# Gate-row broadcast through DRAM split into per-batch transfers, with the matching semaphores and Vector-engine copies

A Trainium2 kernel in raw Bass, reviewed for correctness before it was run.

## The reference

~~~python
import numpy as np
import jax
import jax.numpy as jnp
def _softmax(x, axis=-1):
    return jax.nn.softmax(x, axis=axis)
def _gelu(x):
    return jax.nn.gelu(x, approximate=True)
def _silu(x):
    return jax.nn.silu(x)
def _sigmoid(x):
    return jax.nn.sigmoid(x)
def _layernorm(x, axis=-1, eps=1e-05):
    m = jnp.mean(x, axis=axis, keepdims=True)
    v = jnp.var(x, axis=axis, keepdims=True)
    return (x - m) / jnp.sqrt(v + eps)
def _scatter_add(tgt, idx, src, axis=0):
    return tgt.at[idx].add(src)
def _segment_sum(src, seg, n):
    return jax.ops.segment_sum(src, seg, n)
kernel_name = 'mk_xattn_ffn_d1_seqx_r2_94af1f'
def setup_inputs(seed: int=0):
    np.random.seed(seed)
    _w = jnp.asarray
    def _rec_inputs():
        import jax
        import jax.numpy as jnp
        _rk = jax.random.key(seed)
        x = -0.0002928 + 1 * jax.random.normal(jax.random.fold_in(_rk, 1), (4, 1024, 512), jnp.float32)
        _lenS = 1024 - jax.random.randint(jax.random.fold_in(_rk, 7), (4,), 0, max(1, 1024 // 4) + 1, jnp.int32)
        _lenS2 = 1024 - jax.random.randint(jax.random.fold_in(_rk, 8), (4,), 0, max(1, 1024 // 4) + 1, jnp.int32)
        _ctx_1024P = jax.random.normal(jax.random.fold_in(_rk, 11), (4, 16, 512), jnp.float32)
        _ctx_1024c = jax.random.dirichlet(jax.random.fold_in(_rk, 511), 0.3 * jnp.ones((16,), jnp.float32), (4, 1024))
        _ctx_1024t = jnp.einsum('bsk,bkd->bsd', _ctx_1024c, _ctx_1024P)
        _ctx_1024t = _ctx_1024t * jax.lax.rsqrt(jnp.mean(jnp.square(_ctx_1024t)) + 1e-12) * 0.953939
        ctx_1024 = -1.39393e-06 + 0.999914 * (_ctx_1024t + 0.3 * jax.random.normal(jax.random.fold_in(_rk, 611), (4, 1024, 512), jnp.float32))
        return (x, ctx_1024)
    x, ctx_1024 = _rec_inputs()
    def _L0_xattn_setup():
        import jax, jax.numpy as jnp
        import numpy as np
        EPS_BACKEND = 1e-06
        NORM_EPS = 1e-06
        NUM_HEADS = 4
        def _mlstm_forward(q, k, v, ig_kernel, ig_bias, fg_kernel, fg_bias, outnorm_weight):
            B, S, E = q.shape
            NH = ig_bias.shape[0]
            DH = E // NH
            gate_input = jnp.concatenate([q, k, v], axis=-1)
            igate = gate_input @ ig_kernel + ig_bias
            fgate = gate_input @ fg_kernel + fg_bias
            qh = q.reshape(B, S, NH, DH).transpose(0, 2, 1, 3)
            kh = k.reshape(B, S, NH, DH).transpose(0, 2, 1, 3)
            vh = v.reshape(B, S, NH, DH).transpose(0, 2, 1, 3)
            ig = igate.transpose(0, 2, 1)
            fg = fgate.transpose(0, 2, 1)
            log_fg = jax.nn.log_sigmoid(fg)
            cums = jnp.concatenate([jnp.zeros((B, NH, 1), log_fg.dtype), jnp.cumsum(log_fg, axis=-1)], axis=-1)
            fg_mat = cums[..., :, None] - cums[..., None, :]
            mask = jnp.tril(jnp.ones((S + 1, S + 1), bool))
            fg_mat = jnp.where(mask, fg_mat, -jnp.inf)[..., 1:, 1:]
            log_D = fg_mat + ig[..., None, :]
            max_log_D = jnp.max(log_D, axis=-1, keepdims=True)
            D = jnp.exp(log_D - max_log_D)
            qk = jnp.einsum('bnsd,bntd->bnst', qh, kh) / jnp.sqrt(jnp.float32(DH))
            C = qk * D
            normalizer = jnp.maximum(jnp.abs(C.sum(-1, keepdims=True)), jnp.exp(-max_log_D))
            h = jnp.einsum('bnst,bntd->bnsd', C / (normalizer + EPS_BACKEND), vh)
            h = h.transpose(0, 2, 1, 3)
            mean = h.mean(-1, keepdims=True)
            var = h.var(-1, keepdims=True)
            hn = (h - mean) * jax.lax.rsqrt(var + NORM_EPS) * outnorm_weight
            return hn.reshape(B, S, E)
        key = jax.random.key(seed)
        ks = jax.random.split(key, 8)
        B, S, E, NH = (2, 1024, 512, NUM_HEADS)
        DH = E // NH
        q = jax.random.normal(ks[0], (B, S, E), jnp.float32)
        k = jax.random.normal(ks[1], (B, S, E), jnp.float32)
        v = jax.random.normal(ks[2], (B, S, E), jnp.float32)
        ig_kernel = jax.random.normal(ks[3], (3 * E, NH), jnp.float32) * 0.02
        fg_kernel = jax.random.normal(ks[4], (3 * E, NH), jnp.float32) * 0.02
        ig_bias = jax.random.normal(ks[5], (NH,), jnp.float32) * 0.1
        fg_bias = jnp.linspace(3.0, 6.0, NH, dtype=jnp.float32)
        outnorm_weight = jnp.ones((NH, DH), jnp.float32)
        return {'q': q, 'k': k, 'v': v, 'ig_kernel': ig_kernel, 'ig_bias': ig_bias, 'fg_kernel': fg_kernel, 'fg_bias': fg_bias, 'outnorm_weight': outnorm_weight}
    _L0_xattn_all = _L0_xattn_setup()
    _L0_xattn_in = {k: v for k, v in _L0_xattn_all.items() if k in ('ig_kernel', 'ig_bias', 'fg_kernel', 'fg_bias', 'outnorm_weight')}
    del _L0_xattn_all
    def _L0_ffn_setup():
        import jax, jax.numpy as jnp
        import numpy as np
        HIDDEN = 512
        INNER = 2048
        def _weight_quant(w):
            scale = 1.0 / jnp.clip(jnp.mean(jnp.abs(w)), 1e-05)
            wq = jnp.clip(jnp.round(w * scale), -1.0, 1.0) / scale
            return w + jax.lax.stop_gradient(wq - w)
        def _act_quant(x):
            scale = 127.0 / jnp.clip(jnp.max(jnp.abs(x), axis=-1, keepdims=True), 1e-05)
            xq = jnp.clip(jnp.round(x * scale), -128.0, 127.0) / scale
            return x + jax.lax.stop_gradient(xq - x)
        def _bitlinear(x, w):
            return jnp.einsum('bsi,oi->bso', _act_quant(x), _weight_quant(w))
        key = jax.random.key(seed)
        k0, k1, k2, k3 = jax.random.split(key, 4)
        x = jax.random.normal(k0, (4, 1024, HIDDEN), dtype=jnp.float32)
        w_gate = jax.random.normal(k1, (INNER, HIDDEN), dtype=jnp.float32) / np.sqrt(HIDDEN)
        w_up = jax.random.normal(k2, (INNER, HIDDEN), dtype=jnp.float32) / np.sqrt(HIDDEN)
        w_down = jax.random.normal(k3, (HIDDEN, INNER), dtype=jnp.float32) / np.sqrt(INNER)
        return {'x': x, 'w_gate': w_gate, 'w_up': w_up, 'w_down': w_down}
    _L0_ffn_all = _L0_ffn_setup()
    _L0_ffn_in = {k: v for k, v in _L0_ffn_all.items() if k in ('w_gate', 'w_up', 'w_down')}
    del _L0_ffn_all
    return {'x': x, 'ctx_1024': ctx_1024, 'L0_xattn_ig_kernel': _L0_xattn_in['ig_kernel'], 'L0_xattn_ig_bias': _L0_xattn_in['ig_bias'], 'L0_xattn_fg_kernel': _L0_xattn_in['fg_kernel'], 'L0_xattn_fg_bias': _L0_xattn_in['fg_bias'], 'L0_xattn_outnorm_weight': _L0_xattn_in['outnorm_weight'], 'L0_ffn_w_gate': _L0_ffn_in['w_gate'], 'L0_ffn_w_up': _L0_ffn_in['w_up'], 'L0_ffn_w_down': _L0_ffn_in['w_down']}
def reference(x, ctx_1024, L0_xattn_ig_kernel, L0_xattn_ig_bias, L0_xattn_fg_kernel, L0_xattn_fg_bias, L0_xattn_outnorm_weight, L0_ffn_w_gate, L0_ffn_w_up, L0_ffn_w_down):
    import jax
    import jax.numpy as jnp
    def _L0_xattn_ref(q, k, v, ig_kernel, ig_bias, fg_kernel, fg_bias, outnorm_weight):
        import jax, jax.numpy as jnp
        import numpy as np
        EPS_BACKEND = 1e-06
        NORM_EPS = 1e-06
        NUM_HEADS = 4
        def _mlstm_forward(q, k, v, ig_kernel, ig_bias, fg_kernel, fg_bias, outnorm_weight):
            B, S, E = q.shape
            NH = ig_bias.shape[0]
            DH = E // NH
            gate_input = jnp.concatenate([q, k, v], axis=-1)
            igate = gate_input @ ig_kernel + ig_bias
            fgate = gate_input @ fg_kernel + fg_bias
            qh = q.reshape(B, S, NH, DH).transpose(0, 2, 1, 3)
            kh = k.reshape(B, S, NH, DH).transpose(0, 2, 1, 3)
            vh = v.reshape(B, S, NH, DH).transpose(0, 2, 1, 3)
            ig = igate.transpose(0, 2, 1)
            fg = fgate.transpose(0, 2, 1)
            log_fg = jax.nn.log_sigmoid(fg)
            cums = jnp.concatenate([jnp.zeros((B, NH, 1), log_fg.dtype), jnp.cumsum(log_fg, axis=-1)], axis=-1)
            fg_mat = cums[..., :, None] - cums[..., None, :]
            mask = jnp.tril(jnp.ones((S + 1, S + 1), bool))
            fg_mat = jnp.where(mask, fg_mat, -jnp.inf)[..., 1:, 1:]
            log_D = fg_mat + ig[..., None, :]
            max_log_D = jnp.max(log_D, axis=-1, keepdims=True)
            D = jnp.exp(log_D - max_log_D)
            qk = jnp.einsum('bnsd,bntd->bnst', qh, kh) / jnp.sqrt(jnp.float32(DH))
            C = qk * D
            normalizer = jnp.maximum(jnp.abs(C.sum(-1, keepdims=True)), jnp.exp(-max_log_D))
            h = jnp.einsum('bnst,bntd->bnsd', C / (normalizer + EPS_BACKEND), vh)
            h = h.transpose(0, 2, 1, 3)
            mean = h.mean(-1, keepdims=True)
            var = h.var(-1, keepdims=True)
            hn = (h - mean) * jax.lax.rsqrt(var + NORM_EPS) * outnorm_weight
            return hn.reshape(B, S, E)
        return _mlstm_forward(q, k, v, ig_kernel, ig_bias, fg_kernel, fg_bias, outnorm_weight)
    def _L0_ffn_ref(x, w_gate, w_up, w_down):
        import jax, jax.numpy as jnp
        import numpy as np
        HIDDEN = 512
        INNER = 2048
        def _weight_quant(w):
            scale = 1.0 / jnp.clip(jnp.mean(jnp.abs(w)), 1e-05)
            wq = jnp.clip(jnp.round(w * scale), -1.0, 1.0) / scale
            return w + jax.lax.stop_gradient(wq - w)
        def _act_quant(x):
            scale = 127.0 / jnp.clip(jnp.max(jnp.abs(x), axis=-1, keepdims=True), 1e-05)
            xq = jnp.clip(jnp.round(x * scale), -128.0, 127.0) / scale
            return x + jax.lax.stop_gradient(xq - x)
        def _bitlinear(x, w):
            return jnp.einsum('bsi,oi->bso', _act_quant(x), _weight_quant(w))
        gate = jax.nn.silu(_bitlinear(x, w_gate))
        up = _bitlinear(x, w_up)
        return _bitlinear(gate * up, w_down)
    x = x + _L0_xattn_ref(_layernorm(x, axis=-1), ctx_1024, ctx_1024, L0_xattn_ig_kernel, L0_xattn_ig_bias, L0_xattn_fg_kernel, L0_xattn_fg_bias, L0_xattn_outnorm_weight)
    x = x + _L0_ffn_ref(_layernorm(x, axis=-1), L0_ffn_w_gate, L0_ffn_w_up, L0_ffn_w_down)
    return x
_drawn_inputs = setup_inputs
def setup_inputs(seed=0):
    import zlib
    import numpy as np
    out = dict(_drawn_inputs(seed))
    spreads = {'L0_xattn_outnorm_weight': (1.0, 0.2)}
    factors = {}
    for name, (base, spread) in spreads.items():
        noise = np.random.default_rng([zlib.crc32(name.encode()), seed]).standard_normal(out[name].shape)
        drawn = base * np.exp(spread * noise) if base else spread * noise
        out[name] = jnp.asarray(drawn.astype(out[name].dtype))
    for name, factor in factors.items():
        out[name] = (out[name] * factor).astype(out[name].dtype)
    return out
~~~

## The kernel before

This version passed the check below.

Parts that the change does not touch are left out, as marked.

~~~python
from contextlib import ExitStack
import concourse.bass as bass
from concourse import mybir
F32 = mybir.dt.float32
BF16 = mybir.dt.bfloat16
I16 = mybir.dt.int16
ALU = mybir.AluOpType
ACT = mybir.ActivationFunctionType
AX_X = mybir.AxisListType.X
P = 128
B = 4
NH = 4
DH = 128
E = NH * DH
S = 1024
NG = S // P
BH = B * NH
INNER = 2048
KC = E // P
JB = INNER // 512
JT = INNER // P
GW = P + 8
VW = DH + 1
QSCALE = float(DH) ** -0.5
ROUND_OFFSET = 16384.0
MAGIC = 12582912.0 + ROUND_OFFSET
LN_EPS = 1e-5
NORM_EPS = 1e-6
QUANT_MIN = 1e-5
FULL, FULL_END = 2, NG - 1
NEVER = 1e30
LOWEST = -3e38
TP_ORDER = [
# ... lines 34 to 37 left out
AT_ORDER = [
# ... lines 39 to 47 left out
CREDIT = {"h_done": 2, "o_done": 8, "dn_done": 2, "ht_done": 4}
def program(nc, x, ctx, ctx_t, gate_w, gate_b, norm_w, w_gate, w_up, w_down, rows_dram, out):
    with ExitStack() as stack:
        def sb(name, shape, dt=F32):
            return stack.enter_context(nc.sbuf_tensor(name, shape, dt))
        def psum(name, shape, dt=F32):
            return stack.enter_context(nc.psum_tensor(name, shape, dt))
        def sem(name):
            return stack.enter_context(nc.semaphore(name))
        GU = psum("GU", [P, 4, 512])
        TPB = psum("TPB", [P, 512])
        ACC = psum("ACC", [P, 512])
        ACC1 = ACC[:, :].rearrange("p (k n) -> p k n", k=1)
        AT = psum("AT", [P, 2, 512])
# ... lines 62 to 89 left out
        bc_rows = sb("bc_rows", [BH, 2, P])
        cols = sb("cols", [P, 3, BH])
        bc = sb("bc", [P, BH, 2, P])
        decay = sb("decay", [P, BH])
        floor_n = sb("floor_n", [P, BH])
        CT = sb("CT", [P, BH, P])
        gate_raw = CT[:, 0, 0:3 * KC * 8].rearrange("p (a c k) -> p a c k", a=3, c=KC)
# ... lines 97 to 99 left out
        st_a = sb("st_a", [P, B, 6])
        mv_a = sb("mv_a", [P, B, 2])
        va = sb("va", [P, B])
        ra = sb("ra", [P, B])
        work = sb("work", [P, 2, E])
        st_b = sb("st_b", [P, NH, 6])
        mv_b = sb("mv_b", [P, 2, NH, 2])
        sum_abs = sb("sum_abs", [P, 2, NH])
        den = sb("den", [P, 2, NH])
        pb = sb("pb", [P, 6, NH])
        st_2 = sb("st_2", [P, 6])
        mv_2 = sb("mv_2", [P, 2])
        v2 = sb("v2", [P, 1])
        r2 = sb("r2", [P, 1])
        q2 = sb("q2", [P, 4])
        xs = sb("xs", [P, B])
        cgu = sb("cgu", [P, B, 2])
        xqT = sb("xqT", [P, B, E], BF16)
        amax = sb("amax", [P, 5])
        hs = sb("hs", [P, 2])
        dq = sb("dq", [P, 2])
        WQ = sb("WQ", [P, 3, KC * INNER], BF16)
        WG = WQ[:, 0, :].rearrange("p (c n) -> p c n", c=KC)
        WU = WQ[:, 1, :].rearrange("p (c n) -> p c n", c=KC)
        WD = WQ[:, 2, :].rearrange("p (j n) -> p j n", j=JT)
        FF = sb("FF", [P, KC * INNER])
        h = FF[:, 0:2 * INNER].rearrange("p (r n) -> p r n", r=2)
        sg = FF[:, 4096:5120].rearrange("p (r n) -> p r n", r=2)
        o = FF[:, 5120:6144].rearrange("p (r n) -> p r n", r=2)
        hT = FF[:, 6144:8192].bitcast(BF16).rearrange("p (r n) -> p r n", r=2)
        stage = [WQ[:, 1:3, :].rearrange("p m n -> p (m n)").bitcast(F32), FF[:, :], FF[:, :]]
        asum = sb("asum", [P, 3, 4])
        mw = sb("mw", [P, 3])
        w_factor = sb("w_factor", [P, 3])
        mw127 = sb("mw127", [P, 3])
        x_in = [sem(f"x_in{b}") for b in range(B)]
        v_in = [sem(f"v_in{b}") for b in range(B)]
        k_in = sem("k_in")
        const_in = sem("const_in")
        w_in = [sem(f"w_in{i}") for i in range(12)]
        rows_out = sem("rows_out")
        bc_in = sem("bc_in")
        o_out = [sem(f"o_out{r}") for r in range(2)]
        pool_const = sem("pool_const")
        dve_const = sem("dve_const")
        astat = sem("astat")
        arstd = sem("arstd")
        xn_ready = sem("xn_ready")
        xn_T = sem("xn_T")
        tp_out = sem("tp_out")
        at_out = sem("at_out")
        sg_done = sem("sg_done")
        sc_ready = sem("sc_ready")
        gates_ready = sem("gates_ready")
        rows_T = sem("rows_T")
        nabs_done = sem("nabs_done")
        soft_exp = sem("soft_exp")
        ln_done = sem("ln_done")
        m_done = sem("m_done")
        rows_done = sem("rows_done")
        cols_ready = sem("cols_ready")
        arg_done = sem("arg_done")
        exp_done = sem("exp_done")
        ct_ready = sem("ct_ready")
        qw_ready = sem("qw_ready")
        ku_ready = sem("ku_ready")
        num_done = sem("num_done")
        abs_done = sem("abs_done")
        bstat = sem("bstat")
        brstd = sem("brstd")
        st_mm = sem("st_mm")
        st_done = sem("st_done")
        st_faded = sem("st_faded")
        x1_ready = sem("x1_ready")
        stat2 = sem("stat2")
        rstd2 = sem("rstd2")
        xs_ready = sem("xs_ready")
        xq_ready = sem("xq_ready")
        xq_T = sem("xq_T")
        g_done = sem("g_done")
        u_done = sem("u_done")
        silu_done = sem("silu_done")
        h_done = sem("h_done")
# ... lines 183 to 212 left out
                return self.n
        block = stack.enter_context(nc.Block())
        @block.sync
        def _(sp):
            def load_x(g, b):
                if absent(g):
                    return
                slot, row = g % 3, g * P
                if not isinstance(g, int):
                    slot, row = sp.snap(slot), sp.snap(row)
                n = g * 4 + b
                astat_at, o_done_at = values(sp, n - 3, past("o_done", -12) + n)
                if live(astat_at):
                    sp.wait_ge(astat, astat_at)
                    sp.sem_inc(sp_turn, 1)
                if live(n - 11):
                    sp.wait_ge(o_done, o_done_at)
                sp.sem_inc(sp_turn, 1)
                sp.dma_start(xin[:, bass.ds(slot, 1), b, :], x[b, bass.ds(row, P), :]).then_inc(x_in[b], 16)
            def load_k(g):
                if absent(g):
                    return
                row = g * P
                if not isinstance(g, int):
                    row = sp.snap(row)
                if live(g * 4):
                    sp.wait_ge(sg_done, g * 4)
                sp.sem_inc(sp_turn, 1)
                sp.dma_start(kT[:, :, :, :].rearrange("p b h t -> p (b h t)"),
                             ctx_t[bass.ds(row, P), :]).then_inc(k_in, 16)
            def load_v(g, b):
                if absent(g):
                    return
                row = g * P
                if not isinstance(g, int):
                    row = sp.snap(row)
                if live((g - 1) * 4 + (b + 1)):
                    sp.wait_ge(st_mm, (g - 1) * 4 + (b + 1))
                sp.sem_inc(sp_turn, 1)
                sp.dma_start(vext[:, b, :, 0:DH],
                             ctx[b, bass.ds(row, P), :].rearrange("t (h d) -> t h d", h=NH)).then_inc(v_in[b], 16)
            def spread_rows(g):
                if absent(g):
                    return
                rows_out_at, ct_ready_at = values(sp, (g + 1) * 16, g * 4)
                sp.wait_ge(rows_out, rows_out_at)
                sp.sem_inc(sp_turn, 1)
                if live(ct_ready_at):
                    sp.wait_ge(ct_ready, ct_ready_at)
                    sp.sem_inc(sp_turn, 1)
                    sp.wait_ge(qw_ready, ct_ready_at)
                sp.sem_inc(sp_turn, 1)
                sp.dma_start(bc[:, :, :, :].rearrange("p r k t -> p (r k t)"),
                             rows_dram.rearrange("r n -> (r n)").partition_broadcast(P)).then_inc(bc_in, 16)
            def store(g, b):
                if absent(g):
                    return
                row = g * P
                if not isinstance(g, int):
                    row = sp.snap(row)
                sp.wait_ge(o_done, past("o_done", 0) + (g * 4 + b))
                sp.sem_inc(sp_turn, 1)
                sp.dma_start(out[b, bass.ds(row, P), :], o[:, b % 2, :]).then_inc(o_out[b % 2], 16)
            def load_quarter(m, src, c):
                if m == 2:
                    sp.wait_ge(w_ready, 4 + c + 1)
                    sp.sem_inc(sp_turn, 1)
                sp.dma_start(stage[m][:, 2048 * c:2048 * (c + 1)], src[:, c, :]).then_inc(w_in[4 * m + c], 16)
            def load_weights(m, src):
                for c in range(4):
                    load_quarter(m, src, c)
            def iteration(it):
                step = it if isinstance(it, int) else None
                oldest, former, now, coming = it - 2, it - 1, it, it + 1
                load_x(coming, 0)
                if step == 1:
                    load_quarter(2, w_down, 0)
                    load_quarter(2, w_down, 1)
                    load_quarter(2, w_down, 2)
                    load_quarter(2, w_down, 3)
                load_v(now, 0)
                if step == 0:
                    load_weights(1, w_up)
                load_x(coming, 1)
                load_k(coming)
                load_x(coming, 2)
                store(oldest, 1)
                load_v(now, 1)
                spread_rows(now)
                load_x(coming, 3)
                store(oldest, 2)
                load_v(now, 2)
                if step == -1:
                    load_weights(0, w_gate)
                load_v(now, 3)
                store(oldest, 3)
                store(former, 0)
            for it in range(-1, FULL):
                iteration(it)
            with sp.Fori(FULL, FULL_END) as it:
                iteration(it)
            for it in range(FULL_END, NG + 2):
                iteration(it)
            for r in range(2):
                sp.wait_ge(o_out[r], 16 * (1 + NG * B // 2))
        @block.tensor
        def _(pe):
            passed = {"tp": 0, "at": 0}
            def count_passed(bank, evacuated, use):
                n, passed[bank] = passed[bank], 0
                if n:
                    if use - 1 - n > 0:
                        pe.wait_ge(evacuated, use - 1 - n)
                    pe.sem_inc(evacuated, n)
            def transpose_xn(g, b):
                if absent(g):
                    passed["tp"] += 1
                    return
                count_passed("tp", tp_out, tp_use(f"q{b}", g))
                n = g * 4 + b
                xn_ready_at, tp_out_at = values(pe, n + 1, tp_use(f"q{b}", g) - 1)
                pe.wait_ge(xn_ready, xn_ready_at)
                if live(tp_out_at):
                    pe.wait_ge(tp_out, tp_out_at)
                for k in range(NH):
                    last = nc.tensor.transpose(TPB[:, P * k:P * (k + 1)], xn[:, b % 2, P * k:P * (k + 1)], ident[:, :])
                last.then_inc(xn_T, 1)
            def score(g, b):
                if absent(g):
                    passed["at"] += 1
# ... lines 343 to 383 left out
            def numerators(g, b):
# ... lines 385 to 388 left out
                n = g * 4 + b
                ct_ready_at, st_done_at, at_out_at = values(pe, n + 1, n - 3, at_use(f"num{b}", g) - 1)
                pe.wait_ge(ct_ready, ct_ready_at)
                pe.wait_ge(qw_ready, ct_ready_at)
                if live(st_done_at):
                    pe.wait_ge(st_done, st_done_at)
# ... lines 395 to 550 left out
            for it in range(FULL_END, NG + 2):
                iteration(it)
        @block.scalar
        def _(act):
            def copy_qT(g, b):
                if absent(g):
                    return
                n = g * 4 + b
                xn_T_at, qw_ready_at = values(act, n + 1, n - 3)
                act.wait_ge(xn_T, xn_T_at)
                if live(qw_ready_at):
                    act.wait_ge(qw_ready, qw_ready_at)
                nc.scalar.activation(qT[:, b, :, 0:P], TPB[:, :].rearrange("p (h s) -> p h s", h=NH), ACT.Copy, scale=QSCALE).then_inc(tp_out, 1)
            def copy_scores(g, b):
                if absent(g):
                    return
                n = g * 4 + b
                sg_done_at, ct_ready_at = values(act, n + 1, n - 3)
                act.wait_ge(sg_done, sg_done_at)
                if live(ct_ready_at):
                    act.wait_ge(ct_ready, ct_ready_at)
                nc.scalar.activation(scores[:, b, :].rearrange("p (k h s) -> p k h s", k=2, h=2),
                                     score_banks[:, :, :, 0:P], ACT.Copy).then_inc(sc_ready, 1)
                nc.scalar.activation(gate_parts[:, b, :, :].rearrange("p (k h) c -> p k h c", k=2),
                                     score_banks[:, :, :, P:GW], ACT.Copy).then_inc(at_out, 1)
            def exp_soft(g):
                if absent(g):
                    return
                act.wait_ge(nabs_done, g + 1)
                nc.scalar.activation(soft[:, :], soft[:, :], ACT.Exp).then_inc(soft_exp, 1)
            def log_soft(g):
                if absent(g):
                    return
                act.wait_ge(soft_exp, g + 1)
                nc.scalar.activation(soft[:, :], soft[:, :], ACT.Ln, bias=1.0).then_inc(ln_done, 1)
            def exp_rows(g):
                if absent(g):
                    return
                m_done_at, bc_in_at, rows_T_at = values(act, g + 1, g * 16, g * 2 + 1)
                act.wait_ge(m_done, m_done_at)
                if live(bc_in_at):
                    act.wait_ge(bc_in, bc_in_at)
                act.wait_ge(rows_T, rows_T_at)
                nc.scalar.activation(col_rows[:, 1, :], col_rows[:, 0, :], ACT.Exp, bias=neg_mend[:, 0:1])
                nc.scalar.activation(col_rows[:, 2, :], mld[:, :], ACT.Exp, scale=-1.0)
                nc.scalar.activation(bc_rows[:, 1, :], bc_rows[:, 0, :], ACT.Exp, bias=ref_row[:, 0:1],
                                     scale=-1.0).then_inc(rows_done, 1)
                act.wait_ge(rows_done, g + 1)
                act.dma_start(rows_dram, bc_rows[:, :, :].rearrange("r k t -> r (k t)")).then_inc(rows_out, 16)
            def exp_decay(g, b):
                if absent(g):
                    return
                act.wait_ge(arg_done, g * 4 + (b + 1))
                nc.scalar.activation(CT[:, NH * b:NH * (b + 1), :], CT[:, NH * b:NH * (b + 1), :], ACT.Exp,
                                     scale=-1.0).then_inc(exp_done, 1)
            def abs_sums(g, b):
                if absent(g):
                    return
                num_done_at, brstd_at = values(act, g * 4 + (b + 1), g * 4 + (b - 1))
                act.wait_ge(num_done, num_done_at)
                if live(brstd_at):
                    act.wait_ge(brstd, brstd_at)
                nc.scalar.activation(sum_abs[:, b % 2, :].rearrange("p (k h) -> p k h", k=2), sums,
                                     ACT.Abs).then_inc(abs_done, 1)
            def norm_heads(g, b):
                if absent(g):
                    return
                n = g * 4 + b
                brstd_at, xq_T_at = values(act, n + 1, n - 1)
                act.wait_ge(brstd, brstd_at)
                if live(xq_T_at):
                    act.wait_ge(xq_T, xq_T_at)
                for k in range(NH):
                    last = nc.scalar.activation(work[:, b % 2, P * k:P * (k + 1)],
                                                AT[:, k // 2, VW * (k % 2):VW * (k % 2) + DH], ACT.Identity,
                                                bias=pb[:, 5, k:k + 1], scale=pb[:, 4, k:k + 1])
                last.then_inc(at_out, 1)
            def round_x(g, b):
                if absent(g):
                    return
                act.wait_ge(xs_ready, g * 4 + (b + 1))
                nc.scalar.activation(work[:, b % 2, :], work[:, b % 2, :], ACT.Identity, bias=magic[:, 0:1],
                                     scale=xs[:, b:b + 1]).then_inc(xq_ready, 1)
# ... lines 634 to 654 left out
            def round_h(g, b, half):
                if absent(g):
                    return
                act.wait_ge(hs_ready, g * 4 + (b + 1))
                cut = slice(1024 * half, 1024 * (half + 1))
                nc.scalar.activation(h[:, b % 2, cut], h[:, b % 2, cut], ACT.Identity, bias=magic[:, 0:1],
                                     scale=hs[:, b % 2:b % 2 + 1]).then_inc(hq_ready, 1)
# ... lines 662 to 677 left out
            def weight_divide(m, c):
                if c == 0:
                    act.wait_ge(w_scaled, m + 1)
                act.wait_ge(wsum, 4 * (m + 1))
                cut = slice(2048 * c, 2048 * (c + 1))
                nc.scalar.activation(stage[m][:, cut], stage[m][:, cut], ACT.Identity, bias=magic[:, 0:1],
                                     scale=w_factor[:, m:m + 1]).then_inc(w_rounded, 1)
# ... lines 685 to 792 left out
            act.dma_start(bias_col[:, :], gate_b).then_inc(const_in, 16)
            act.dma_start(norm_bc[:, :], norm_w.rearrange("h d -> (h d)").partition_broadcast(P)).then_inc(const_in, 16)
            act.wait_ge(dve_const, 1)
            for it in range(-1, FULL):
# ... lines 797 to 802 left out
        def _(dve):
            count = Count()
            V = nc.vector
# ... lines 806 to 845 left out
                V.scalar_tensor_tensor(soft[:, :], if_rows[:, 1, :], -1.0, if_rows[:, 1, :], ALU.mult,
                                       ALU.min).then_inc(nabs_done, 1)
            def cumulate_rows(g):
                if absent(g):
                    return
                ln_done_at, rows_out_at = values(dve, g + 1, g * 16)
                dve.wait_ge(ln_done, ln_done_at)
                if live(rows_out_at):
                    dve.wait_ge(rows_out, rows_out_at)
                V.scalar_tensor_tensor(soft[:, :], if_rows[:, 1, :], 0.0, soft[:, :], ALU.min, ALU.subtract).then_inc(dve_seq, 1)
                s = count.next()
                dve.wait_ge(dve_seq, s)
                V.tensor_tensor_scan(cums[:, :], soft[:, :], soft[:, :], carry[:, 0:1], ALU.add, ALU.bypass).then_inc(dve_seq, 1)
                s = count.next()
                dve.wait_ge(dve_seq, s)
                V.tensor_tensor(col_rows[:, 0, :], if_rows[:, 0, :], cums[:, :], ALU.subtract).then_inc(dve_seq, 1)
                s = count.next()
                V.tensor_copy(carry[:, :], cums[:, P - 1:P]).then_inc(dve_seq, 1)
                c = count.next()
                dve.wait_ge(dve_seq, c)
                V.tensor_tensor_scan(bc_rows[:, 0, :], col_rows[:, 0, :], col_rows[:, 0, :], ref_row[:, 0:1],
                                     ALU.max, ALU.max).then_inc(dve_seq, 1)
                s = count.next()
                dve.wait_ge(dve_seq, s)
                V.tensor_tensor(mld[:, :], cums[:, :], bc_rows[:, 0, :], ALU.add).then_inc(dve_seq, 1)
                count.next()
                V.tensor_scalar(neg_mend[:, :], bc_rows[:, 0, P - 1:P], -1.0, None, ALU.mult).then_inc(m_done, 1)
            def copy_cols(g):
                if absent(g):
                    return
                rows_T_at, ku_ready_at = values(dve, g * 2 + 2, g * 4)
                dve.wait_ge(rows_T, rows_T_at)
                if live(ku_ready_at):
                    dve.wait_ge(ku_ready, ku_ready_at)
                V.tensor_copy(ref_row[:, :], bc_rows[:, 0, P - 1:P]).then_inc(dve_seq, 1)
                count.next()
                V.tensor_copy(cols[:, :, :], TPB[:, 0:3 * BH].rearrange("p (k r) -> p k r", k=3)).then_inc(dve_seq, 1)
                s = count.next()
                dve.wait_ge(dve_seq, s)
                dve.sem_inc(tp_out, 1)
                dve.sem_inc(cols_ready, 1)
            def spread_small(g):
                if absent(g):
                    return
                dve.wait_ge(bc_in, (g + 1) * 16)
                V.tensor_copy(decay[:, :], bc[:, :, 1, P - 1]).then_inc(dve_seq, 1)
                count.next()
                V.tensor_copy(floor_n[:, :], cols[:, 2, :]).then_inc(dve_seq, 1)
                count.next()
            def decay_argument(g, b):
                if absent(g):
                    return
                n = g * 4 + b
                if live(n - 3):
                    dve.wait_ge(num_done, n - 3)
                for k in range(NH):
                    r = NH * b + k
                    last = V.scalar_tensor_tensor(CT[:, r, :], bc[:, r, 0, :], cols[:, 0, r:r + 1], mask[:, :],
                                                  ALU.subtract, ALU.max)
                last.then_inc(arg_done, 1)
            def weigh(g, b):
                if absent(g):
                    return
                n = g * 4 + b
                sc_ready_at, exp_done_at = values(dve, n + 1, n + 1)
                dve.wait_ge(sc_ready, sc_ready_at)
                dve.wait_ge(exp_done, exp_done_at)
                r = slice(NH * b, NH * (b + 1))
                V.tensor_tensor(CT[:, r, :], CT[:, r, :], scores[:, b, :].rearrange("p (h s) -> p h s", h=NH),
                                ALU.mult).then_inc(ct_ready, 1)
            def head_stats(g, b):
                if absent(g):
                    return
                n = g * 4 + b
                abs_done_at, brstd_at = values(dve, n + 1, n - 1)
                dve.wait_ge(abs_done, abs_done_at)
                if live(brstd_at):
                    dve.wait_ge(brstd, brstd_at)
                for k in range(NH):
                    V.bn_stats(st_b[:, k, :], AT[:, k // 2, VW * (k % 2):VW * (k % 2) + DH]).then_inc(dve_seq, 1)
                    s = count.next()
                dve.wait_ge(dve_seq, s)
                for k in range(NH):
                    V.bn_aggr(mv_b[:, b % 2, k, :], st_b[:, k, :])
                V.tensor_tensor(den[:, b % 2, :], sum_abs[:, b % 2, :], floor_n[:, NH * b:NH * (b + 1)],
                                ALU.max).then_inc(bstat, 1)
            def state_update(g, b):
                if absent(g):
                    return
# ... lines 935 to 937 left out
                dve.wait_ge(st_faded, st_faded_at)
                r = slice(NH * b, NH * (b + 1))
                V.tensor_tensor(state[:, r, :].rearrange("p (k h) c -> p k (h c)", k=2),
                                state[:, r, :].rearrange("p (k h) c -> p k (h c)", k=2),
# ... lines 942 to 1047 left out
            def weight_round(m, c):
                cut = slice(2048 * c, 2048 * (c + 1))
                dve.wait_ge(w_rounded, 4 * m + c + 1)
                V.tensor_scalar(WQ[:, m, cut], stage[m][:, cut], MAGIC, -1.0, ALU.subtract, ALU.max).then_inc(dve_seq, 1)
# ... lines 1052 to 1054 left out
            def iteration(it):
# ... lines 1056 to 1078 left out
                cumulate_rows(now)
                x_norm(coming, 0, slot_coming)
                state_update(former, 1)
                copy_hT(oldest, 2)
                result(oldest, 1, slot_oldest)
                multiply(oldest, 3, 2)
                x1_stats(former, 1, slot_former)
                if step == 1:
                    weight_round(2, 3)
                multiply(oldest, 3, 3)
                head_stats(former, 2)
                x_stats(coming, 1, slot_coming)
                h_scale(oldest, 3)
                multiply(former, 0, 0)
                if step == 0:
                    weight_round(0, 0)
                x1_scale(former, 1, slot_former)
                copy_cols(now)
                multiply(former, 0, 1)
                if step == 0:
                    weight_scale(1)
                state_update(former, 2)
                copy_hT(oldest, 3)
                h_max(former, 0)
                x1_stats(former, 2, slot_former)
                head_stats(former, 3)
                multiply(former, 0, 2)
                result(oldest, 2, slot_oldest)
                multiply(former, 0, 3)
                if step == 0:
                    weight_round(0, 1)
                h_scale(former, 0)
                x1_scale(former, 2, slot_former)
                if step == 0:
                    weight_round(0, 2)
                multiply(former, 1, 0)
                multiply(former, 1, 1)
                x1_stats(former, 3, slot_former)
                state_update(former, 3)
                x1_scale(former, 3, slot_former)
                x_norm(coming, 1, slot_coming)
                spread_small(now)
                decay_argument(now, 0)
                if step == 0:
                    weight_round(0, 3)
                multiply(former, 1, 2)
                result(oldest, 3, slot_oldest)
                multiply(former, 1, 3)
                x_stats(coming, 2, slot_coming)
                decay_argument(now, 1)
                x_norm(coming, 2, slot_coming)
                weigh(now, 0)
                x_stats(coming, 3, slot_coming)
                copy_hT(former, 0)
                weigh(now, 1)
                h_max(former, 1)
                if step == 0:
                    weight_round(1, 0)
                h_scale(former, 1)
                if step == 0:
                    weight_round(1, 1)
                x_norm(coming, 3, slot_coming)
                decay_argument(now, 2)
                if step == 0:
                    weight_round(1, 2)
                head_stats(now, 0)
                if step == -1:
                    weight_scale(0)
                if step == 0:
                    weight_round(1, 3)
                multiply(former, 2, 0)
                multiply(former, 2, 1)
                decay_argument(now, 3)
                result(former, 0, slot_former)
                weigh(now, 2)
                h_max(former, 2)
                state_update(now, 0)
                weigh(now, 3)
                multiply(former, 2, 2)
                copy_hT(former, 1)
                multiply(former, 2, 3)
                if count.n:
                    dve.wait_ge(dve_seq, count.n)
                    dve.sem_clear(dve_seq)
                    count.n = 0
            V.memset(state[:, :, :], 0.0)
            V.memset(magic[:, :], MAGIC)
            V.memset(carry[:, :], 0.0)
            V.memset(ref_row[:, :], LOWEST)
            V.memset(vext[:, :, :, DH:VW], 1.0)
            dve.wait_ge(const_in, 16 * 3)
            V.tensor_scalar(gate_q[:, :, :], gate_raw[:, 0, :, :], 1.0 / QSCALE, None, ALU.mult).then_inc(dve_seq, 1)
            count.next()
            for b in range(B):
                V.tensor_tensor(qT[:, b, :, P:GW], gate_raw[:, 1, :, :], gate_raw[:, 2, :, :], ALU.add).then_inc(dve_seq, 1)
                s = count.next()
            dve.wait_ge(dve_seq, s)
            dve.sem_inc(dve_const, 1)
            for s, credit in ((h_done, "h_done"), (o_done, "o_done")):
                dve.sem_inc(s, CREDIT[credit])
            dve.sem_inc(dn_done, CREDIT["dn_done"])
            dve.sem_inc(ht_done, CREDIT["ht_done"])
            for r in range(2):
                dve.sem_inc(o_out[r], 16)
            dve.wait_ge(pool_const, 1)
            for it in range(-1, FULL):
                iteration(it)
            with dve.Fori(FULL, FULL_END) as it:
                iteration(it)
            for it in range(FULL_END, NG + 2):
                iteration(it)
        @block.gpsimd
        def _(pool):
            count = Count()
            G = nc.gpsimd
            def slot_of(g):
                return g % 3 if isinstance(g, int) else pool.snap(g % 3)
            def x_rstd(g, b):
                if absent(g):
                    return
                n = g * 4 + b
                pool.wait_ge(astat, n + 1)
                pool.sem_inc(pool_turn, 1)
                G.tensor_scalar(va[:, b:b + 1], mv_a[:, b, 1:2], LN_EPS, 1.0, ALU.add, ALU.mult).then_inc(pool_seq, 1)
                s = count.next()
                pool.wait_ge(pool_seq, s)
                G.tensor_tensor(ra[:, b:b + 1], va[:, b:b + 1], minus_half[:, 0:1], ALU.pow).then_inc(arstd, 1)
            def weigh_q(g, b):
                if absent(g):
                    return
                n = g * 4 + b
                bc_in_at, tp_out_at, num_done_at = values(pool, (g + 1) * 16, tp_use(f"q{b}", g), n - 3)
                pool.wait_ge(bc_in, bc_in_at)
                pool.wait_ge(tp_out, tp_out_at)
                if live(num_done_at):
                    pool.wait_ge(num_done, num_done_at)
                r = slice(NH * b, NH * (b + 1))
                G.tensor_tensor(qw[:, r, :], qT[:, b, :, 0:P], bc[:, r, 1, :],
                                ALU.mult).then_inc(qw_ready, 1)
            def weigh_keys(g, b):
                if absent(g):
                    return
                n = g * 4 + b
                cols_ready_at, v_in_at, st_mm_at = values(pool, g + 1, (g + 1) * 16, n - 3)
                pool.wait_ge(cols_ready, cols_ready_at)
                pool.wait_ge(v_in[b], v_in_at)
                if live(st_mm_at):
                    pool.wait_ge(st_mm, st_mm_at)
                G.tensor_tensor(ku[:, b, :, :], vext[:, b, :, 0:DH],
                                cols[:, 1, NH * b:NH * (b + 1)].broadcast_to([P, NH, DH]), ALU.mult).then_inc(ku_ready, 1)
            def head_scale(g, b):
                if absent(g):
                    return
                n = g * 4 + b
                pool.wait_ge(bstat, n + 1)
                pool.sem_inc(pool_turn, 1)
                r = b % 2
                G.tensor_scalar(pb[:, 0, :], den[:, r, :], NORM_EPS, NORM_EPS ** 0.5, ALU.add, ALU.mult).then_inc(pool_seq, 1)
                s = count.next()
                G.tensor_scalar(pb[:, 3, :], mv_b[:, r, :, 0], -1.0, 0.0, ALU.mult, ALU.add).then_inc(pool_seq, 1)
                count.next()
                pool.wait_ge(pool_seq, s)
                G.tensor_tensor(pb[:, 1, :], pb[:, 0, :], pb[:, 0, :], ALU.mult).then_inc(pool_seq, 1)
                s = count.next()
                pool.wait_ge(pool_seq, s)
                G.tensor_tensor(pb[:, 2, :], pb[:, 1, :], mv_b[:, r, :, 1], ALU.add).then_inc(pool_seq, 1)
                s = count.next()
                pool.wait_ge(pool_seq, s)
                G.tensor_tensor(pb[:, 4, :], pb[:, 2, :], minus_half[:, 0:NH], ALU.pow).then_inc(pool_seq, 1)
                s = count.next()
                pool.wait_ge(pool_seq, s)
                G.tensor_tensor(pb[:, 5, :], pb[:, 3, :], pb[:, 4, :], ALU.mult).then_inc(brstd, 1)
            def fade_state(g, b):
                if absent(g):
                    return
                num_done_at, = values(pool, g * 4 + (b + 1))
                pool.wait_ge(num_done, num_done_at)
                r = slice(NH * b, NH * (b + 1))
                G.tensor_tensor(state[:, r, :], state[:, r, :], decay[:, r].broadcast_to([P, NH, VW]),
                                ALU.mult).then_inc(st_faded, 1)
            def residual(g, b, slot):
# ... lines 1260 to 1330 left out
def kernel(x, ctx_1024, L0_xattn_ig_kernel, L0_xattn_ig_bias, L0_xattn_fg_kernel, L0_xattn_fg_bias,
# ... lines 1332 to 1337 left out
    arrays = {
# ... lines 1339 to 1342 left out
        "gate_b": np.tile(np.stack([L0_xattn_ig_bias, L0_xattn_fg_bias], axis=1), (B, 1)),
# ... lines 1344 to 1349 left out
    args = [nc.dram_tensor(f"in_{k}", a.shape, F32, kind="ExternalInput").ap() for k, a in arrays.items()]
    rows = nc.dram_tensor("gate_rows", (BH, 2 * P), F32, kind="Internal").ap()
    out = nc.dram_tensor("out", (B, S, E), F32, kind="ExternalOutput").ap()
# ... lines 1353 to 1356 left out
~~~

## The change

The broadcast of the gate rows from `rows_dram` into `bc` becomes four transfers per step, one for each batch's four heads, each with its own semaphore `bc_in[b]`. A transfer needs only its own batch's block of `bc` to be free, and the consumers of batch `b` start when that batch's rows have landed. The small copies on the Vector engine are split to match: `keep_floor` runs once per step, and `keep_decay(now, b)` runs just before `decay_argument(now, b)`.

~~~diff
--- before.py
+++ after.py
@@ -137,9 +137,9 @@
         k_in = sem("k_in")
         const_in = sem("const_in")
         w_in = [sem(f"w_in{i}") for i in range(12)]
         rows_out = sem("rows_out")
-        bc_in = sem("bc_in")
+        bc_in = [sem(f"bc_in{b}") for b in range(B)]
         o_out = [sem(f"o_out{r}") for r in range(2)]
         pool_const = sem("pool_const")
         dve_const = sem("dve_const")
         astat = sem("astat")
@@ -250,21 +250,23 @@
                     sp.wait_ge(st_mm, (g - 1) * 4 + (b + 1))
                 sp.sem_inc(sp_turn, 1)
                 sp.dma_start(vext[:, b, :, 0:DH],
                              ctx[b, bass.ds(row, P), :].rearrange("t (h d) -> t h d", h=NH)).then_inc(v_in[b], 16)
-            def spread_rows(g):
-                if absent(g):
-                    return
-                rows_out_at, ct_ready_at = values(sp, (g + 1) * 16, g * 4)
+            def spread_rows(g, b):
+                if absent(g):
+                    return
+                n = g * 4 + b
+                rows_out_at, ct_ready_at = values(sp, (g + 1) * 16, n - 3)
                 sp.wait_ge(rows_out, rows_out_at)
                 sp.sem_inc(sp_turn, 1)
                 if live(ct_ready_at):
                     sp.wait_ge(ct_ready, ct_ready_at)
                     sp.sem_inc(sp_turn, 1)
                     sp.wait_ge(qw_ready, ct_ready_at)
                 sp.sem_inc(sp_turn, 1)
-                sp.dma_start(bc[:, :, :, :].rearrange("p r k t -> p (r k t)"),
-                             rows_dram.rearrange("r n -> (r n)").partition_broadcast(P)).then_inc(bc_in, 16)
+                r = slice(NH * b, NH * (b + 1))
+                sp.dma_start(bc[:, r, :, :].rearrange("p r k t -> p (r k t)"),
+                             rows_dram[r, :].rearrange("r n -> (r n)").partition_broadcast(P)).then_inc(bc_in[b], 16)
             def store(g, b):
                 if absent(g):
                     return
                 row = g * P
@@ -297,9 +299,12 @@
                 load_k(coming)
                 load_x(coming, 2)
                 store(oldest, 1)
                 load_v(now, 1)
-                spread_rows(now)
+                spread_rows(now, 0)
+                spread_rows(now, 1)
+                spread_rows(now, 2)
+                spread_rows(now, 3)
                 load_x(coming, 3)
                 store(oldest, 2)
                 load_v(now, 2)
                 if step == -1:
@@ -588,9 +593,10 @@
                     return
                 m_done_at, bc_in_at, rows_T_at = values(act, g + 1, g * 16, g * 2 + 1)
                 act.wait_ge(m_done, m_done_at)
                 if live(bc_in_at):
-                    act.wait_ge(bc_in, bc_in_at)
+                    for b in range(B):
+                        act.wait_ge(bc_in[b], bc_in_at)
                 act.wait_ge(rows_T, rows_T_at)
                 nc.scalar.activation(col_rows[:, 1, :], col_rows[:, 0, :], ACT.Exp, bias=neg_mend[:, 0:1])
                 nc.scalar.activation(col_rows[:, 2, :], mld[:, :], ACT.Exp, scale=-1.0)
                 nc.scalar.activation(bc_rows[:, 1, :], bc_rows[:, 0, :], ACT.Exp, bias=ref_row[:, 0:1],
@@ -883,15 +889,19 @@
                 s = count.next()
                 dve.wait_ge(dve_seq, s)
                 dve.sem_inc(tp_out, 1)
                 dve.sem_inc(cols_ready, 1)
-            def spread_small(g):
-                if absent(g):
-                    return
-                dve.wait_ge(bc_in, (g + 1) * 16)
-                V.tensor_copy(decay[:, :], bc[:, :, 1, P - 1]).then_inc(dve_seq, 1)
+            def keep_floor(g):
+                if absent(g):
+                    return
+                V.tensor_copy(floor_n[:, :], cols[:, 2, :]).then_inc(dve_seq, 1)
                 count.next()
-                V.tensor_copy(floor_n[:, :], cols[:, 2, :]).then_inc(dve_seq, 1)
+            def keep_decay(g, b):
+                if absent(g):
+                    return
+                dve.wait_ge(bc_in[b], (g + 1) * 16)
+                r = slice(NH * b, NH * (b + 1))
+                V.tensor_copy(decay[:, r], bc[:, r, 1, P - 1]).then_inc(dve_seq, 1)
                 count.next()
             def decay_argument(g, b):
                 if absent(g):
                     return
@@ -1116,16 +1126,18 @@
                 x1_stats(former, 3, slot_former)
                 state_update(former, 3)
                 x1_scale(former, 3, slot_former)
                 x_norm(coming, 1, slot_coming)
-                spread_small(now)
+                keep_floor(now)
+                keep_decay(now, 0)
                 decay_argument(now, 0)
                 if step == 0:
                     weight_round(0, 3)
                 multiply(former, 1, 2)
                 result(oldest, 3, slot_oldest)
                 multiply(former, 1, 3)
                 x_stats(coming, 2, slot_coming)
+                keep_decay(now, 1)
                 decay_argument(now, 1)
                 x_norm(coming, 2, slot_coming)
                 weigh(now, 0)
                 x_stats(coming, 3, slot_coming)
@@ -1137,8 +1149,9 @@
                 h_scale(former, 1)
                 if step == 0:
                     weight_round(1, 1)
                 x_norm(coming, 3, slot_coming)
+                keep_decay(now, 2)
                 decay_argument(now, 2)
                 if step == 0:
                     weight_round(1, 2)
                 head_stats(now, 0)
@@ -1147,8 +1160,9 @@
                 if step == 0:
                     weight_round(1, 3)
                 multiply(former, 2, 0)
                 multiply(former, 2, 1)
+                keep_decay(now, 3)
                 decay_argument(now, 3)
                 result(former, 0, slot_former)
                 weigh(now, 2)
                 h_max(former, 2)
@@ -1207,9 +1221,9 @@
                 if absent(g):
                     return
                 n = g * 4 + b
                 bc_in_at, tp_out_at, num_done_at = values(pool, (g + 1) * 16, tp_use(f"q{b}", g), n - 3)
-                pool.wait_ge(bc_in, bc_in_at)
+                pool.wait_ge(bc_in[b], bc_in_at)
                 pool.wait_ge(tp_out, tp_out_at)
                 if live(num_done_at):
                     pool.wait_ge(num_done, num_done_at)
                 r = slice(NH * b, NH * (b + 1))
~~~

## The check

The check is the build for the chip, then a run in the instruction-level simulator with its race detector on. The run must end, and the outputs must be finite and agree with the reference within bounds. The ways it can end:

A. it passes
B. a data race: two accesses to the same memory (SBUF, PSUM or DRAM) that nothing orders, a PSUM bank conflict among them
C. a semaphore race: a wait that different increments can meet, or an increment or clear that is not ordered with a wait and can change what the wait sees
D. deadlock or hang: instructions wait on each other for ever, whether the build finds the cycle, the simulator stops, or the run times out
E. NaN or inf turns up in an output or on the way
F. wrong values: finite, but they differ from the reference by more than the check allows
G. a read of memory that was never written or still holds another tile's data, or an access out of bounds
H. the build refuses the kernel: no space, an operand or instruction that the hardware rules do not allow, or a check of the builder such as low-precision accumulation
I. the chip stops the program with an error

## The review, before the run

**`bc`, write after read.** `spread_rows(g, b)` overwrites `bc[:, 4b:4b+4]`. The readers of the previous contents are `keep_decay(g-1, b)` and `decay_argument(g-1, b)` on DVE, and `weigh_q(g-1, b)` on Pool.
- The new threshold is `n - 3` = 4(g-1)+b+1. This is exactly the `ct_ready` count after `weigh(g-1, b)` and the `qw_ready` count after `weigh_q(g-1, b)`.
- For g=1, b=0 it is 1. For b=3 it is 4g, the old value. For g=0 it is at most 0, so `live` drops the wait.
- `weigh` waits for `exp_done`, which follows `arg_done`. `keep_decay` is earlier on DVE, so `ct_ready` covers both DVE readers.
- The visible DVE order of `weigh` is 0, 1, 2, 3. The Pool order of `weigh_q` is not shown, but `numerators` and `copy_qT` already rely on it being 0 to 3.

**`bc`, read after write.** `weigh_q` waits `pool.wait_ge(bc_in[b], bc_in_at)` at (g+1)*16 and reads only its own block. `decay_argument` has no `bc_in` wait of its own. Each of the four calls is preceded on DVE by `keep_decay(now, b)` with the same `b`, which waits `bc_in[b]`.

**`rows_dram`.** Four transfers now read it. `exp_rows(g)` waits for all four semaphores at g*16 before it issues the next write. Each transfer waits `rows_out` at (g+1)*16, so no transfer reads stale rows.

**Semaphore counts.** Each `bc_in[b]` gets 16 per step from one DMA.
- The next DMA on that semaphore needs `rows_out` of the following step, which comes after ACT saw the previous 16.
- At most one transfer per semaphore is therefore in flight. The Trainium skill page "DMA: Bandwidth & Descriptors" asks for one semaphore per in-flight slot, and this satisfies it. A single shared `bc_in` over four transfers would not.
- No clear or credit touches these semaphores in the code shown.

**`decay`.** It is now written in slices.
- Pool's `fade_state(g-1, b)` read it earlier. DVE runs `state_update(former, 3)` before `keep_decay(now, 0)`, and `state_update` waits `st_faded`, so the old reads are finished.
- `fade_state(now, 0)` may run beside `keep_decay(now, 3)`. They touch columns 0–3 and 12–15, which are disjoint.
- The new value reaches Pool through `weigh`, `ct_ready`, `numerators` and `num_done`.

**`floor_n`.** `keep_floor` no longer waits for the broadcast and needs no such wait. It reads `cols`, and `copy_cols` already waited `dve_seq` after writing it. `head_stats(former, 3)`, the last old reader, is earlier on DVE, with `dve_seq` waits between, as in `state_update(former, 3)`. `head_stats(now, 0)` waits a later `dve_seq` count before reading `floor_n`.

**`dve_seq`.** Increments rise from two to five per step. Each one is paired with `count.next()` behind the same `absent` return, so the wait and clear at the end of the iteration still agree.

**Orderings lost by the earlier start.** The old `bc_in` wait implied that all of the previous step's weighting was done.
- DVE still knows this from `state_update(former, 3)`.
- `CT` and `qw` keep their own `num_done` waits at `n - 3`.
- `rows_out` itself follows `cumulate_rows(now)`, which comes after `weigh(former, 3)` on DVE.

**Deadlock.** Every new wait is a subset of an old one or equal to it, at the same place or later in each engine's order. The fourth transfer has the old transfer's whole condition. `load_x(coming, 3)` behind it waits for nothing more than before.

**Shapes and build.** `rows_dram[r, :]` is four whole rows, so `(r n)` merges to 1024 elements. The destination slice of `bc` is also 1024 contiguous elements per partition. `bc[:, r, 1, P - 1]` and `decay[:, r]` are both [128, 4]. Three more semaphores should fit. Numerics are unchanged.

**Least trusted place.** The hidden Pool order and the register use of the extra `values` calls on SP inside `Fori` deserve the least trust. DVE makes many more such calls in its loop, which suggests the latter is harmless. A leftover use of `bc_in` as a single semaphore in hidden lines would stop the build, but all four uses visible in the old text were changed.

Chances: A 0.93, B 0.025, C 0.01, D 0.01, E 0.003, F 0.007, G 0.003, H 0.01, I 0.002.

Forecast: A

## The result

The version passed the check. It also gave the right result on a Trainium2 chip.

## Why

The change cuts one transfer into four and moves each consumer's wait to its own quarter. It holds because the quarters are disjoint in `bc` and `decay`, and every ordering that the data still needs is kept.

**Overwriting `bc`.** `spread_rows(g, b)` writes only `bc[:, r, :, :]` with `r = slice(NH * b, NH * (b + 1))`. It waits for `ct_ready` and `qw_ready` at `n - 3`, which is 4(g-1)+b+1. For g=1 the four values are 1, 2, 3 and 4.

That is the count once `weigh(g-1, b)` and `weigh_q(g-1, b)` are done, provided both run in order 0 to 3. The Vector order is printed. The Pool order is not, but `numerators` already waits for `qw_ready` at `n + 1` and needs the same order in a version that passed.

For the Vector readers there is a second ordering. The transfer waits for `rows_out`, which follows `exp_rows(g)`, which waits for `m_done`. `m_done` comes from `cumulate_rows(g)`, after `weigh(g-1, 3)` in Vector program order.

For the Pool readers `qw_ready` is the direct wait. Printed lines point to a second ordering here too: `copy_qT(g, b)` waits for `qw_ready` at the same `n - 3` before it overwrites `qT`, and the gates of step g that `cumulate_rows(g)` takes up need that step's q. The lines between are hidden. With `n - 4` in `spread_rows`, the order would rest on such other chains. This variant was not run.

**Reading `bc`.** Pool waits with `pool.wait_ge(bc_in[b], bc_in_at)`. `decay_argument` has no such wait and depends on `dve.wait_ge(bc_in[b], (g + 1) * 16)` in `keep_decay`. All four calls of `decay_argument(now, b)` have `keep_decay(now, b)` directly before them. One call left out or placed after would have left that read unordered (not run).

**Separate semaphores.** Each `bc_in[b]` has at most one transfer in flight, because the next one needs `rows_out` of the next step. ACT issues that write only after `act.wait_ge(bc_in[b], bc_in_at)` has passed for every `b`.

On one shared semaphore, four transfers in flight could mix their partial increments. A count of 16 would then not mean that batch 0 had landed. This was not run.

**Reuse of `rows_dram`.** The same loop in `exp_rows` holds back the next write until all four reads have finished. There is a second ordering: each `keep_decay(g, b)` waits for its own `bc_in[b]` on the Vector engine before `cumulate_rows(g+1)`, whose `m_done` `exp_rows(g+1)` awaits. A wait on one of the four only would have left the other three reads to chains such as that one (not run).

**`decay` and `floor_n`.** `keep_decay` writes columns `r`, and `fade_state` reads `decay[:, r]` of its own batch. Pool may therefore fade batch 0 while the Vector engine writes batch 3.

The new value reaches Pool through `weigh`, `ct_ready`, `numerators` and `num_done`. The old readers are closed off by `dve.wait_ge(st_faded, st_faded_at)` in `state_update(former, 3)`, whose threshold is not printed.

`keep_floor` needs no broadcast: it reads `cols`, which `copy_cols` finished behind a `dve_seq` wait. `head_stats(former, 3)` stands before it with `dve_seq` waits between, as in `state_update(former, 3)`, and `head_stats(now, 0)` waits for a later `dve_seq` count before it reads.

**Counting.** `dve_seq` gains three increments per step, each with `count.next()`, so the wait and clear at the end of the iteration still match.

The evidence does not settle whether the split saves time.

## On a chip

A simulator pass leaves open how transfers in flight together finish on the real DMA engines; the Trainium skill page "DMA: Bandwidth & Descriptors" says up to 16 engines finish independently and only the full count means that all data landed. The code waits for full multiples of 16 on a semaphore with one transfer in flight, and the chip result was right. A right result does not prove every timing.

## The review in hindsight

The forecast was right. The deciding step was working out `n - 3` as "4(g-1)+b+1" and matching it to the counts after `weigh(g-1, b)` and `weigh_q(g-1, b)`. With it went the check that each `decay_argument(now, b)` has its own `keep_decay(now, b)` before it.

The hidden Pool order was handled soundly, by noting that `numerators` and `copy_qT` already rely on it.

One point stayed half used. The review notes that "`rows_out` itself follows `cumulate_rows(now)`, which comes after `weigh(former, 3)` on DVE", but does not conclude that the `ct_ready` wait is then already covered. That leaves the Pool readers, for which the relaxed `qw_ready` wait is the direct ordering. The verdict does not change.

## What to carry to other kernels

When one transfer is split into several and consumers wait for single parts, give each part its own completion semaphore, and check that the next transfer on it cannot start before the previous full count was seen. Recompute each relaxed threshold with real numbers, and confirm that the counted producers run in that order. Make whoever overwrites the shared source wait for all the parts. Look for consumers without a wait of their own that relied on an earlier instruction's wait, and see that each part still has one before it.
